# A change to a kernel

A Trainium2 kernel in Tile for eight cores. Each change is traced through the code before it is run; then its result is given, and at the end why.

## The inputs

From the reference program:

~~~python
kernel_name = 'mk_sandwich_d1_jaxref_r8_35c113'
~~~

The reference program's inputs, by name, type and shape, before any split over the cores:

~~~text
L0_attn_x: bfloat16 [2, 1024, 128]
L0_attn_Wq: bfloat16 [128, 128]
L0_attn_bq: bfloat16 [128]
L0_attn_Wk: bfloat16 [128, 128]
L0_attn_bk: bfloat16 [128]
L0_attn_Wv: bfloat16 [128, 128]
L0_attn_bv: bfloat16 [128]
L0_attn_Wo: bfloat16 [128, 128]
L0_attn_bo: bfloat16 [128]
L0_ffn_Wqkv: bfloat16 [6, 128, 3072]
L0_ffn_q_scale: bfloat16 [6, 64]
L0_ffn_k_scale: bfloat16 [6, 64]
L0_ffn_Wo: bfloat16 [6, 1024, 128]
L0_ffn_ln_g: bfloat16 [6, 128]
L0_ffn_ln_b: bfloat16 [6, 128]
L0_ffn_W1: bfloat16 [6, 128, 682]
L0_ffn_b1: bfloat16 [6, 682]
L0_ffn_W2: bfloat16 [6, 341, 128]
L0_ffn_b2: bfloat16 [6, 128]
~~~

## The kernel

This version passes the check below. Parts that the changes do not touch are left out, as marked.

~~~python
import numpy as np
import ml_dtypes
import concourse.bass as bass
import concourse.tile as tile
from concourse import mybir
BF = mybir.dt.bfloat16
F32 = mybir.dt.float32
I32 = mybir.dt.int32
A = mybir.AluOpType
AF = mybir.ActivationFunctionType
X = mybir.AxisListType.X
G = [list(range(8))]
DEPTH = 6
NEG = -1e30
def input_shard_spec():
    return {"L0_attn_x": (None, ("core_a", "core_b", "hbm"), None)}
def _consts():
    i = np.arange(32)[:, None]
    jj = np.arange(64)[None, :]
    ms = np.where((jj >= i) & (jj <= i + 32), 0.0, NEG)
    ms = np.tile(ms, (4, 1))
    ms0 = ms.copy()
# ... lines 23 to 31 left out
    for c in range(8):
        core[c, :, :64] = ms0 if c == 0 else ms
        core[c, :, 64:] = mt0 if c == 0 else mt
    p = np.arange(128)
    com = {}
    com["ident"] = np.eye(128)
    com["center"] = np.eye(128) - 1.0 / 128
    com["mean"] = np.full((128, 128), 1.0 / 128)
    com["idlo"] = np.eye(128) * (np.arange(128) < 64)
    com["idup"] = np.eye(128) * (np.arange(128) >= 64)
# ... lines 42 to 56 left out
    inv = 1.0 / 10000.0 ** (half / 64)
    fr = t[:, None] * inv[None]
    base = (half + 0.4 * 64) / (1.4 * 64)
    sc = base[None] ** ((t[:, None] - 512) / 16.0)
    cos, sin = np.cos(fr), np.sin(fr)
    cc = np.concatenate
    cos, sin = 256 * cos, 256 * sin
    rot = np.stack([
        8 * cc([cos * sc, cos * sc], 1), 8 * cc([-sin * sc, sin * sc], 1),
        cc([cos / sc, cos / sc], 1), cc([-sin / sc, sin / sc], 1)], 1)
    rot = rot.reshape(8, 128, 256).astype(np.float32)
    return core.astype(ml_dtypes.bfloat16), com, offs, rot
BIAS = {}
POOLW = ()
LAT = {"PE": .18, "ACT": .14, "DVE": .13, "POOL": .1, "SP": .1, "NOP": 0.0}
CLS = {"dq": 2, "tq": 3, "e": 2, "S": 4, "T": 4, "pt": 2, "O": 4, "sm": 3, "f": 2, "h": 4}
PAIR = ("S", "O")
NBANK, NPAIR = 7, 6
COLS = {"dq": 512, "tq": 64, "e": 64, "pt": 64, "ot": 64, "S": 24, "S0": 24, "F": 32, "O": 16, "tv": 512, "h": 384, "hb": 768, "wop0": 1024, "wop": 256, "f20": 200, "f2": 384, "f": 128, "var": 128}
class Unit:
    pass
class Graph:
    def __init__(self):
        self.units, self.wr, self.tid = [], {}, 0
    def unit(self, eng, dur, fn, r=(), w=(), alloc=(), free=(), cls=None, slots=0, tbl=None):
        un = Unit()
        un.eng, un.dur, un.fn, un.r, un.w, un.alloc, un.free, un.cls, un.slots, un.tbl = eng, dur, fn, list(r), list(w), list(alloc), list(free), cls, slots, tbl
        un.i = len(self.units)
        un.dummy, un.scale = False, 1
        un.tid, self.tid = self.tid, self.tid + 1
        self.units.append(un)
        for k in un.w:
            self.wr.setdefault(k, []).append(un)
        return un
    def schedule(self):
        for un in self.units:
            un.deps = [d for k in un.r for d in self.wr[k]]
# ... lines 94 to 110 left out
        for un in self.units:
            un.prio += 30.0 * (un.tbl == "P")
        for un in self.units:
            un.prio += BIAS.get(un.tid, 0.0)
        engs = ["PE", "ACT", "DVE", "POOL", "SP", "NOP"]
        free_at = {e: 0.0 for e in engs}
        ready = {e: [] for e in engs}
# ... lines 118 to 126 left out
        while n < len(self.units):
            best = None
            for e in engs:
                for un in ready[e]:
                    t = max(free_at[e] + (1.28 if un.tbl not in (None, "P", cur) else 0.0), un.rt)
                    pick = None
                    if un.alloc:
# ... lines 134 to 212 left out
def kernel(tc, ins, outs):
    nc = tc.nc
    v, s, g, te = nc.vector, nc.scalar, nc.gpsimd, nc.tensor
# ... lines 216 to 222 left out
    with st:
        cp = st.enter_context(tc.sbuf_pool(name="const", bufs=1))
# ... lines 225 to 228 left out
        def psum(b, nm, dt=F32, m=1):
            shape = [128, 512 if dt == F32 else 1024] if m == 1 else [128, 2, 512]
            return pa.tile(shape, dt, name=nm, tag=f"b{b}{m}", bufs=1, offset=2048 * b)
        def bank(name, dt=F32):
            turn[0] += 1
            return psum(turn[0] % 8, name, dt)
        small = bank
        xin = cp.tile([128, 2, 128], BF, name="xin")
        nc.sync.dma_start(out=xin[:], in_=ins["L0_attn_x"].rearrange("n p d -> p n d"))
        com = cp.tile([128, com_np.shape[1]], BF, name="com")
        nc.scalar.dma_start(out=com[:], in_=com_d[:, :])
        c_ = {k: com[:, o:o + n] for k, (o, n) in OFF.items()}
        wr = cp.tile([128, 4, 128], BF, name="wr")
        for n, nm in enumerate(["Wk", "Wv", "Wq", "Wo"]):
            nc.sync.dma_start(out=wr[:, n, :], in_=ins["L0_attn_" + nm][:, :])
        brow = cp.tile([128, 3, 128], BF, name="brow")
# ... lines 245 to 247 left out
        bq = cp.tile([128, 1], BF, name="bq")
        nc.sync.dma_start(out=bq[:], in_=ins["L0_attn_bq"][:].rearrange("(p o) -> p o", o=1))
        qs = cp.tile([128, 2, DEPTH, 64], BF, name="qs")
        nc.sync.dma_start(out=qs[:, 0], in_=ins["L0_ffn_q_scale"][:, :].rearrange("(o l) d -> o l d", o=1).to_broadcast([128, DEPTH, 64]))
        nc.sync.dma_start(out=qs[:, 1], in_=ins["L0_ffn_k_scale"][:, :].rearrange("(o l) d -> o l d", o=1).to_broadcast([128, DEPTH, 64]))
        wqkv = [cp.tile([128, 3072], BF, name=f"wqkv{i}") for i in range(3)]
        wo = [cp.tile([128, 8, 128], BF, name=f"wo{i}") for i in range(3)]
        w1 = [cp.tile([128, 2, 384], BF, name=f"w1_{i}") for i in range(3)]
        w2 = [cp.tile([128, 3, 128], BF, name=f"w2_{i}") for i in range(3)]
        lng = cp.tile([128, DEPTH], BF, name="lng")
        lnb = cp.tile([128, DEPTH], BF, name="lnb")
        bb = cp.tile([128, 384], BF, name="bb")
# ... lines 260 to 263 left out
        def load_a(l, j):
            nc.sync.dma_start(out=wqkv[l % 3][:, 1024 * j:1024 * j + 1024], in_=ins["L0_ffn_Wqkv"][l, :, 1024 * j:1024 * j + 1024])
        def load_o(l):
            nc.sync.dma_start(out=wo[l % 3][:], in_=ins["L0_ffn_Wo"][l].rearrange("(c p) d -> p c d", p=128))
        def load_f(l):
            nc.sync.dma_start(out=w1[l % 3][:, :, :341], in_=ins["L0_ffn_W1"][l].rearrange("p (h f) -> p h f", h=2))
            nc.sync.dma_start(out=w2[l % 3][:, 0:2, :], in_=ins["L0_ffn_W2"][l, 0:256].rearrange("(c p) d -> p c d", p=128))
            nc.sync.dma_start(out=w2[l % 3][:85, 2, :], in_=ins["L0_ffn_W2"][l, 256:341])
        pid_s = nc.sync.partition_id()
        core = cp.tile([128, 128], BF, name="core")
        nc.sync.dma_start(out=core[:], in_=core_d[bass.ds(pid_s, 1), :, :].rearrange("o p f -> p (o f)"))
        rot = cp.tile([128, 4, 64], F32, name="rot")
        nc.sync.dma_start(out=rot[:], in_=rot_d[bass.ds(pid_s, 1), :, :].rearrange("o p (f d) -> p (o f) d", f=4))
        for nm, t in (("ln_g", lng), ("ln_b", lnb)):
            nc.sync.dma_start(out=t[:], in_=ins["L0_ffn_" + nm][:, :].rearrange("l d -> d l"), allow_slow_non_contiguous=True)
        nc.sync.dma_start(out=bb[0:12, 0:341], in_=ins["L0_ffn_b1"][:, :].rearrange("l (h f) -> (l h) f", h=2))
        nc.sync.dma_start(out=bb[32:38, 0:128], in_=ins["L0_ffn_b2"][:, :])
        eps5 = cp.tile([128, 1], F32, name="eps5")
        v.memset(eps5[:], 1e-5)
        tiny = cp.tile([128, 1], F32, name="tiny")
        v.memset(tiny[:], 1e-30)
        row0 = c_["ident"][:, 0:1].to_broadcast([128, 128])
        evs = cp.tile([128, 8, 18], F32, name="evs")
        every = cp.tile([128, 8, 256], BF, name="every")
        eva = cp.tile([128, DEPTH, 2, 9, 1], BF, name="eva")
        evx = cp.tile([128, DEPTH, 2, 9, 1], BF, name="evx")
        evk = cp.tile([128, 2, 2, 9, 256], BF, name="evk")
        evh = cp.tile([128, DEPTH, 2, 9, 32], BF, name="evh")
        vt = [[cp.tile([128, 2, 8, 65], BF, name=f"vt{n}{i}") for i in range(2)] for n in range(2)]
        vp = [[cp.tile([128, 3, 8, 65], BF, name=f"vp{n}{i}") for i in range(2)] for n in range(2)]
        xbt = [[cp.tile([128, 161], BF, name=f"xb{n}{i}") for i in range(3)] for n in range(2)]
        vas = [cp.tile([128, 129], BF, name=f"va{n}") for n in range(2)]
        for t in vas:
            g.memset(t[:, 128:129], 1.0)
        for a in xbt:
            for t in a:
                g.memset(t[0:64, 160:161], 0.0)
                g.memset(t[64:128, 32:33], 0.0)
# ... lines 302 to 309 left out
        pid_v = v.partition_id()
        cc = st.enter_context(tc.collective(replica_groups=G, shared_outs=[t[:] for t in (evs, every, eva, evx, evk, evh)], sems=12 * DEPTH + 3))
        slot_of = {}
        def send(ev, src, key, pat="R p f -> S p R f"):
            slot_of[key] = cc.sems[len(slot_of)]
            return cc.remote_dma_broadcast_einops(ev, src, remote_sem=slot_of[key], repeat=pat)
        def arrive(ev, key, inc):
            cc.wait_inc(slot_of[key], inc, acquire=[ev])
        def rstd_tok(var, nm, w=2):
            t = wp.tile([128, w], F32, name=nm)
            s.activation(t[:], var, AF.Ln, bias=eps5[:])
            s.activation(t[:], t[:], AF.Exp, scale=-0.5)
            return t
        def ln_tok(src, dst, nm):
            mv = wp.tile([128, 2, 2], F32, name="mv")
            for n in range(2):
                bs = wp.tile([128, 6], F32, name="bs")
                v.bn_stats(bs[:], src(n))
                v.bn_aggr(mv[:, n], bs[:])
            r = rstd_tok(mv[:, :, 1], "rs" + nm)
            for n in range(2):
                v.tensor_scalar(dst(n), src(n), mv[:, n, 0:1], r[:, n:n + 1], A.subtract, A.mult)
        E_ = mybir.EngineType
        st.enter_context(tc.manual_schedule(engines={E_.PE, E_.Activation, E_.DVE, E_.Pool}))
        s.preload_act_table_set("natural_log_exp_and_others")
        xn = wp.tile([128, 2, 128], BF, name="xn")
        ln_tok(lambda n: xin[:, n, :], lambda n: xn[:, n, :], "a")
        wt = cp.tile([128, 4, 128], BF, name="wt")
        pt = small("pt", BF)
        for n in range(2):
            te.transpose(pt[:, n * 128:(n + 1) * 128], wr[:, n, :], c_["ident"])
        s.copy(wt[:, 0:2].rearrange("p a b -> p (a b)"), pt[:, :256])
        xnT = wp.tile([128, 256], BF, name="xnT")
        px = small("px", BF)
        for n in range(2):
            te.transpose(px[:, n * 128:(n + 1) * 128], xn[:, n, :], c_["ident"])
        v.tensor_copy(xnT[:], px[:, :256])
        kvs = wp.tile([128, 2, 9], F32, name="kvs")
        kv = [bank("kv") for _ in range(2)]
        kvp = [bank("kvp") for _ in range(2)]
        es = [wp.tile([128, 128], F32, name="phe") for _ in range(2)]
        rr = [wp.tile([128, 128], F32, name="phr") for _ in range(2)]
        pk = [wp.tile([128, 128], BF, name="pk") for _ in range(2)]
        kvm = [wp.tile([128, 8, 16], F32, name="kvm") for _ in range(2)]
        for n in range(2):
            te.matmul(kv[n][:, 0:256], row0, brow[:, 0:2, :].rearrange("o a b -> o (a b)"), start=True, stop=False)
            te.matmul(kv[n][:, 0:256], xnT[:, n * 128:(n + 1) * 128], wt[:, 0:2, :].rearrange("p a b -> p (a b)"), start=False, stop=True)
        for n in range(2):
            s.activation(es[n][:], kv[n][:, 0:128], AF.Exp)
            s.copy(vas[n][:, 0:128], kv[n][:, 128:256])
            v.tensor_scalar(rr[n][:], kv[n][:, 0:128], 0.0, None, A.max)
            v.scalar_tensor_tensor(pk[n][:], es[n][:], 1.0, rr[n][:], A.min, A.add)
            te.matmul(kvp[n][:, 0:129], pk[n][:], vas[n][:], start=True, stop=True)
        for n in range(2):
            v.tensor_tensor(kvm[n][:], kvp[n][:, 0:128].rearrange("p (h e) -> p e h", h=16), c_["bd"][:, None, :].to_broadcast([128, 8, 16]), A.mult)
            v.tensor_reduce(kvs[:, n, 0:8], kvm[n][:], X, A.add)
            s.copy(kvs[:, n, 8:9], kvp[n][:, 128:129])
        inc = send(evs[:], kvs[:].rearrange("p n f -> p (n f)"), "evs")
        arrive(evs[:], "evs", inc)
        pt2 = small("pt", BF)
        for n in range(2):
            te.transpose(pt2[:, n * 128:(n + 1) * 128], wr[:, 2 + n, :], c_["ident"])
        s.copy(wt[:, 2:4].rearrange("p a b -> p (a b)"), pt2[:, :256])
        bqf = cp.tile([128, 1], F32, name="bqf")
# ... lines 374 to 378 left out
        load_f(0)
        qp = small("qp")
        te.matmul(qp[:, 0:256], wt[:, 2, :], xnT[:], start=True, stop=True)
        e = wp.tile([128, 256], F32, name="phe2")
        r = wp.tile([128, 256], F32, name="phr2")
        phq = wp.tile([128, 256], BF, name="phq")
        s.activation(e[:], qp[:, 0:256], AF.Exp, bias=bqf[:])
        v.tensor_scalar(r[:], qp[:, 0:256], bqf[:], 0.0, A.add, A.max)
        v.scalar_tensor_tensor(phq[:], e[:], 1.0, r[:], A.min, A.add)
        tab = cp.tile([128, 4, DEPTH, 64], BF, name="tab")
        for l0, l1 in ((0, 1), (1, DEPTH)):
            for f in range(4):
                q_ = qs[:, f // 2, l0:l1].rearrange("p l (b d) -> p l b d", b=2)
                if f % 2:
                    q_ = q_[:, :, ::-1]
                g.tensor_tensor(tab[:, f, l0:l1].rearrange("p l (b d) -> p l b d", b=2), rot[:, f][:, None, :].to_broadcast([128, l1 - l0, 64]).rearrange("p l (b d) -> p l b d", b=2), q_, A.mult)
        lngf = cp.tile([128, DEPTH], F32, name="lngf")
        v.tensor_copy(lngf[:], lng[:])
        kvt = wp.tile([128, 2, 9], F32, name="kvt")
        v.tensor_reduce(kvt[:].rearrange("p n f -> p (n f)"), evs[:].rearrange("p r f -> p f r"), X, A.add)
        kbd, zbd = [], []
        for n in range(2):
            k_ = wp.tile([128, 16, 8], BF, name="kbd")
            v.tensor_tensor(k_[:], kvt[:, n, None, 0:8].to_broadcast([128, 16, 8]), c_["bd"][:, :, None].to_broadcast([128, 16, 8]), A.mult)
            z_ = wp.tile([128, 16], BF, name="zbd")
            s.mul(z_[:], c_["bd"], kvt[:, n, 8:9])
            kbd.append(k_)
            zbd.append(z_)
        x1 = cp.tile([128, 2, 128], F32, name="x1")
        lat = wp.tile([128, 2, 128], F32, name="lat")
        aos = [bank("ao"), bank("ao")]
        lo2 = bank("lo")[:, 0:288].rearrange("p (n f) -> p n f", n=2)
        lob = wp.tile([128, 2, 128], BF, name="lob")
        for n in range(2):
            te.matmul(aos[n][:, 0:128], row0, brow[:, 2, :], start=True, stop=False)
        for n in range(2):
            te.matmul(lo2[:, n, 0:128], phq[:, n * 128:(n + 1) * 128], kbd[n][:].rearrange("p a b -> p (a b)"), start=True, stop=True)
            te.matmul(lo2[:, n, 128:144], phq[:, n * 128:(n + 1) * 128], zbd[n][:], start=True, stop=True)
        nr = wp.tile([128, 2, 16], F32, name="nr")
        v.tensor_scalar(nr[:], lo2[:, :, 128:144], 1e-6, None, A.add)
        v.reciprocal(nr[:], nr[:])
        v.tensor_tensor(lob[:].rearrange("p n (h e) -> p n h e", h=16), lo2[:, :, 0:128].rearrange("p n (h e) -> p n h e", h=16), nr[:, :, :, None].to_broadcast([128, 2, 16, 8]), A.mult)
        pt = small("pt", BF)
        for n in range(2):
            te.transpose(pt[:, n * 128:(n + 1) * 128], lob[:, n, :], c_["ident"])
        lot = wp.tile([128, 2, 128], BF, name="lot")
        v.tensor_copy(lot[:].rearrange("p a b -> p (a b)"), pt[:, 0:256])
        for n in (1, 0):
            te.matmul(aos[n][:, 0:128], lot[:, n, :], wt[:, 3, :], start=False, stop=True)
        mvs = wp.tile([128, 4, 2], F32, name="mvs")
        rsd = wp.tile([128, 4], F32, name="rsd")
        x0 = wp.tile([128, 2, 128], BF, name="x0")
        def stat(src, k):
            bs = wp.tile([128, 6], F32, name="bs2", bufs=4)
            v.bn_stats(bs[:], src)
            v.bn_aggr(mvs[:, k], bs[:])
            s.activation(rsd[:, k:k + 1], mvs[:, k, 1:2], AF.Ln, bias=eps5[:])
            s.activation(rsd[:, k:k + 1], rsd[:, k:k + 1], AF.Exp, scale=-0.5)
        def norm(dst, src, k):
            v.tensor_scalar(dst, src, mvs[:, k, 0:1], rsd[:, k:k + 1], A.subtract, A.mult)
        stat(aos[1][:, 0:128], 1)
        stat(aos[0][:, 0:128], 0)
        norm(lat[:, 1], aos[1][:, 0:128], 1)
        v.tensor_tensor(x1[:, 1], lat[:, 1], xin[:, 1], A.add)
        stat(x1[:, 1], 3)
        norm(lat[:, 0], aos[0][:, 0:128], 0)
        v.tensor_tensor(x1[:, 0], lat[:, 0], xin[:, 0], A.add)
        norm(x0[:, 1], x1[:, 1], 3)
        stat(x1[:, 0], 2)
        x1p = cp.tile([128, 2, 128], F32, name="x1p")
# ... lines 449 to 451 left out
        XF = [cp.tile([128, 161], BF, name=f"XF{n}") for n in range(2)]
        def lo_(t):
            return t[0:64, 32:160]
        def up_(t):
            return t[64:128, 32:160] if any(t is y for y in XF) else t[64:128, 33:161]
        def op_(t):
            return t[:, 32:160]
        for n in (1, 0):
            if n == 0:
                norm(x0[:, 0], x1[:, 0], 2)
            pt = small("ptf", BF)
            te.transpose(pt[:, 0:128], x0[:, n, :], c_["ident"])
            v.tensor_copy(up_(xbt[n][0]), pt[64:128, 0:128])
            s.copy(lo_(xbt[n][0]), pt[0:64, 0:128])
        G_ = Graph()
        TT, TS = v.tensor_tensor, v.tensor_scalar
        wt_ = {}
        def W_(key, shape, dt, name, bufs):
            if key not in wt_:
                wt_[key] = wp.tile(shape, dt, name=name, bufs=bufs)
            return wt_[key]
        xbs = {}
        def X_(l, st, n):
            if (l, st) == (DEPTH, "a"):
                return XF[n]
            return xbt[n][(2 * l + (st == "b")) % 3]
        pm = {}
        GR = ((0, 4), (4, 8))
        def layer(l):
            wl = [[("la", l, j)] if l else [] for j in range(3)]
            wb, wf = ([("lo", l)], [("lw", l)]) if l else ([], [])
            G_.tid = 100
            W, wo_, w1_, w2_ = wqkv[l % 3], wo[l % 3], w1[l % 3], w2[l % 3]
            u = G_.unit
            last = l == DEPTH - 1
            def tile_(n):
                N = (l, n)
                vt_, vp_ = vt[n][l % 2], vp[n][l % 2]
                QT = lambda: W_(("qT", N), [128, 8, 128], BF, f"qT{n}", 2)
                KT = lambda: W_(("kT", N), [128, 8, 160], BF, f"kT{n}", 2)
                xa = lambda: op_(X_(l, "a", n))
                xd = [("x", l, "a", n), ("xh", l, "a", n)]
                def norms(hf):
                    K = (l, n, hf)
                    for i in range(2):
                        def f(bk, i=i):
                            d = pm["dq", K, i] = psum(bk[0], "dq")
                            for c in range(4):
                                cc = hf * 8 + i * 4 + c
                                te.matmul(d[:, c * 128:(c + 1) * 128], W[:, cc * 128:(cc + 1) * 128], xa(), start=True, stop=True)
                        u("PE", .22, f, r=xd + wl[hf], w=[("dq", K, i)], alloc=[("dq", K, i)], cls="dq", slots=8)
                        def f(bk, i=i):
                            sq = W_(("sq", K, i), [128, 4, 128], BF, f"sq{n}", 4)
                            s.activation(sq[:].rearrange("p a b -> p (a b)"), pm["dq", K, i][:], AF.Square, scale=256.0)
                        u("ACT", .48, f, r=[("dq", K, i)], w=[("sq", K)], free=[("dq", K, i)])
                    def f(bk):
                        ss = pm["ss", K] = psum(bk[0], "ss")
                        for c in range(8):
                            te.matmul(ss[:, 2 * c:2 * c + 2], wt_["sq", K, c // 4][:, c % 4], c_["two"], start=True, stop=True)
                    u("PE", .35, f, r=[("sq", K)], w=[("ss", K)], alloc=[("ss", K)], cls="sm", slots=16)
                    def f(bk):
                        y = W_(("y", K), [128, 16], F32, f"y{n}{hf}", 2)
                        s.activation(y[:], pm["ss", K][:, 0:16], AF.Ln, bias=tiny[:])
                    u("ACT", .18, f, r=[("ss", K)], w=[("y1", K)], free=[("ss", K)], tbl="E")
                    def f(bk):
                        s.activation(wt_["y", K][:], wt_["y", K][:], AF.Exp, scale=-0.5)
                    u("ACT", .11, f, r=[("y1", K)], w=[("y", K)], tbl="E")
                def rope(hf, gi):
                    K = (l, n, hf)
                    R = (l, n, hf, gi)
                    c0, c1 = GR[gi]
                    m = c1 - c0
                    h = 2 * m
                    TA, TB = tab[:, 2 * hf, l], tab[:, 2 * hf + 1, l]
                    def f(bk):
                        t = pm["tq", R] = psum(bk[0], "tq")
                        o = hf * 1024 + c0 * 128
                        te.matmul(t[:, 0:m * 128], xa(), W[:, o:o + m * 128], start=True, stop=True)
                    u("PE", .04 + .055 * m, f, r=xd + wl[hf], w=[("tq", R)], alloc=[("tq", R)], cls="tq", slots=2)
                    def f(bk):
                        qn = W_(("qn", R), [128, 8, 64], BF, "qn", 5)
                        v.scalar_tensor_tensor(qn[:, 0:h], wt_["y", K][:, 2 * c0:2 * c1, None].to_broadcast([128, h, 64]), 1e12 / 256.0, pm["tq", R][:, 0:h * 64].rearrange("p (h d) -> p h d", h=h), A.min, A.mult)
                    u("DVE", .06 + .133 * m, f, r=[("tq", R), ("y", K)], w=[("qn", R)], free=[("tq", R)])
                    def f(bk):
                        uu = W_(("u", R), [128, 8, 64], BF, "u", 5)
                        TT(uu[:, 0:h], wt_["qn", R][:, 0:h], TA[:, None, :].to_broadcast([128, h, 64]), A.mult)
                    u("DVE", .06 + .067 * m, f, r=[("qn", R)], w=[("u", R)])
                    def f(bk):
                        w = W_(("w", R), [128, 8, 64], BF, "w", 5)
                        (g.tensor_tensor if hf == 0 else TT)(w[:, 0:h].rearrange("p h (b d) -> p h b d", b=2), wt_["qn", R][:, 0:h].rearrange("p h (b d) -> p h b d", b=2)[:, :, ::-1], TB[:, None, :].to_broadcast([128, h, 64]).rearrange("p h (b d) -> p h b d", b=2), A.mult)
                    if hf == 0:
                        u("POOL", .07 + .29 * m, f, r=[("qn", R)], w=[("w", R)])
                    else:
                        u("DVE", .06 + .067 * m, f, r=[("qn", R)], w=[("w", R)])
                    if False:
                        def f(bk):
                            a = W_(("a", R), [128, 8, 64], BF, "a", 4)
                            g.tensor_tensor(a[:, 0:h], wt_["u", R][:, 0:h], wt_["w", R][:, 0:h], A.add)
                        u("POOL", .07 + .29 * m, f, r=[("u", R), ("w", R)], w=[("a", R)])
                        def f(bk):
                            e = pm["e", R] = psum(bk[0], "e", BF)
                            af = wt_["a", R][:].rearrange("p h d -> p (h d)")
                            for c in range(m):
                                te.transpose(e[:, c * 128:(c + 1) * 128], af[:, c * 128:(c + 1) * 128], c_["ident"])
                        u("PE", .066 * m, f, r=[("a", R)], w=[("e", R)], alloc=[("e", R)], cls="e", slots=2 * m)
                    else:
                        def f(bk):
                            e = pm["e", R] = psum(bk[0], "e")
                            uf, wf = wt_["u", R][:].rearrange("p h d -> p (h d)"), wt_["w", R][:].rearrange("p h d -> p (h d)")
                            for c in range(m):
                                te.matmul(e[:, c * 128:(c + 1) * 128], uf[:, c * 128:(c + 1) * 128], c_["ident"], start=True, stop=False)
                                te.matmul(e[:, c * 128:(c + 1) * 128], wf[:, c * 128:(c + 1) * 128], c_["ident"], start=False, stop=True)
                        u("PE", .125 * m, f, r=[("u", R), ("w", R)], w=[("e", R)], alloc=[("e", R)], cls="e", slots=4 * m)
                    def f(bk):
                        dst = QT()[:, c0:c1] if hf == 0 else KT()[:, c0:c1, 32:160]
                        s.copy(dst, pm["e", R][:, 0:m * 128].rearrange("p (c t) -> p c t", c=m))
# ... lines 568 to 570 left out
                        def f(bk, k=k):
                            t = pm["tv", N, k] = psum(bk[0], "tv")
                            te.matmul(t[:], xa(), W[:, 2048 + k * 512:2048 + (k + 1) * 512], start=True, stop=True)
                        u("PE", .27, f, r=xd + wl[2], w=[("tv", N, k)], alloc=[("tv", N, k)], cls="tq", slots=2)
                        def f(bk, k=k):
                            s.copy(vt_[:, :, 4 * k:4 * k + 4, 0:64], pm["tv", N, k][:].rearrange("p (c r d) -> p r c d", c=4, r=2))
                        u("ACT", .48, f, r=[("tv", N, k)], w=[("v", N)], free=[("tv", N, k)])
                    def f(bk):
                        t = pm["tw", N] = psum(bk[0], "tw")
                        Wr = W[:, 2048:3072].rearrange("p (c r d) -> p r c d", c=8, r=2)
                        for r in range(2):
                            te.matmul(t[64 * r:64 * r + 64, :].rearrange("p (c d) -> p c d", c=8), X_(l, "a", n)[:, 0:64], Wr[:, r], start=True, stop=True, skip_group_check=True)
                    u("PE", .48, f, r=xd + wl[2] + [("xw", l, n)], w=[("tw", N)], alloc=[("tw", N)], cls="tq", slots=4)
                    def f(bk):
                        s.copy(vp_[:, 0, :, 0:64], pm["tw", N][:].rearrange("p (c d) -> p c d", c=8))
                    u("ACT", .48, f, r=[("tw", N)], w=[("vh", N)], free=[("tw", N)])
                    def f(bk):
                        for d0, d1, sl, s0, r in ((0, 64, 1, 32, 0), (64, 128, 1, 32, 1), (0, 64, 2, 64, 0), (64, 128, 2, 0, 1)):
                            nc.sync.dma_start(out=vp_[d0:d1, sl], in_=vt_[s0:s0 + d1 - d0, r])
                    u("SP", .8, f, r=[("v", N)], w=[("vp0", N)])
                    u("NOP", 2.0, None, r=[("vp0", N)], w=[("vp", N)])
                def vv(r, w, c):
                    R = slice(64 * r, 64 * r + 64)
                    if (r, w) in ((0, 1), (1, 3)):
                        return vt_[R, r, c]
                    return vp_[R, {0: 0, 2: 1}.get(w, 2), c]
# ... lines 597 to 601 left out
                def ksend(gi):
                    c0, c1 = GR[gi]
                    m = c1 - c0
                    def f(bk):
                        ks = W_(("ksend", N), [128, 8, 32], BF, f"ksend{n}", 2)
                        g.tensor_copy(ks[:, c0:c1], KT()[:, c0:c1, 128:160])
                    u("POOL", .07 + .035 * m, f, r=[("qk", (l, n, 1, gi))], w=[("ks", N)])
                for gi in range(2):
                    ksend(gi)
                def f(bk):
                    inc = send(evk[:, l % 2, n, 1:9], wt_["ksend", N][:].rearrange("p a b -> p (a b)"), ("k", N))
                    arrive(evk[:, l % 2, n, 1:9], ("k", N), inc)
# ... lines 614 to 616 left out
                def f(bk):
                    v.tensor_copy(KT()[:, :, 0:32], evk[:, l % 2, n, bass.ds(pid_v, 1), :].rearrange("p o (a b) -> p (o a) b", b=32))
                u("DVE", .2, f, r=[("evk", N)], w=[("kh", N)])
                vee()
                def att(gi):
# ... lines 622 to 624 left out
                    MS, MT = core[:, 0:64], core[:, 64:128]
                    def f(bk):
                        qT, kT = QT(), KT()
                        S = pm["S", Ng] = psum(bk[0], "S", m=2)
                        for r in range(2):
                            te.matmul(S[:, r, 0:m * 64].rearrange("p (c k) -> p c k", c=m), c_["ident"], MS[:, None, :].to_broadcast([128, m, 64]), start=True, stop=True)
                        for c in range(m):
                            for w in range(1, 4):
                                for r in range(2):
                                    o = 32 * w
                                    te.matmul(S[32 * w:32 * w + 32, r, c * 64:c * 64 + 64], qT[64 * r:64 * r + 64, c0 + c, o:o + 32], kT[64 * r:64 * r + 64, c0 + c, o:o + 64], start=False, stop=True, skip_group_check=True)
                    u("PE", .10 + .12 * m, f, r=[("qk", (l, n, 0, gi)), ("qk", (l, n, 1, gi))], w=[("S0", Ng)], alloc=[("S", Ng)], cls="S", slots=4 + 12 * m)
                    def f(bk):
                        qT, kT, S = QT(), KT(), pm["S", Ng]
                        for c in range(m):
                            for r in range(2):
                                te.matmul(S[0:32, r, c * 64:c * 64 + 64], qT[64 * r:64 * r + 64, c0 + c, 0:32], kT[64 * r:64 * r + 64, c0 + c, 0:64], start=False, stop=True, skip_group_check=True)
                    u("PE", .02 + .05 * m, f, r=[("S0", Ng), ("kh", N)], w=[("S", Ng)], slots=4 * m)
                    def f(bk):
                        mp = W_(("mp", Ng), [128, 2, 4], BF, "mp", 4)
                        v.tensor_reduce(mp[:, :, 0:m], pm["S", Ng][:, :, 0:m * 64].rearrange("p r (c k) -> p r c k", c=m), X, A.max, negate=True)
                    u("DVE", .06 + .134 * m, f, r=[("S", Ng)], w=[("mp", Ng)])
                    def f(bk):
                        for r in range(2):
                            te.matmul(pm["S", Ng][:, r, 0:m * 64].rearrange("p (c k) -> p c k", c=m), c_["ident"], wt_["mp", Ng][:, r, 0:m, None].to_broadcast([128, m, 64]), start=False, stop=True, skip_group_check=True)
                    u("PE", .03 + .06 * m, f, r=[("mp", Ng)], w=[("F", Ng)], slots=4)
                    def f(bk):
                        P_ = W_(("P", Ng), [128, 4, 2, 64], BF, "P", 4)
                        s.activation(P_[:, 0:m].rearrange("p c r k -> p r c k"), pm["S", Ng][:, :, 0:m * 64].rearrange("p r (c k) -> p r c k", c=m), AF.Exp)
                    u("ACT", .05 + .107 * m, f, r=[("F", Ng)], w=[("P", Ng)], free=[("S", Ng)], tbl="E")
                    def f(bk):
                        pt = pm["pt", Ng] = psum(bk[0], "ptp", BF)
                        for c in range(m):
                            te.transpose(pt[:, c * 128:(c + 1) * 128], wt_["P", Ng][:, c].rearrange("p r k -> p (r k)"), c_["ident"])
                    u("PE", .066 * m, f, r=[("P", Ng)], w=[("pt", Ng)], alloc=[("pt", Ng)], cls="pt", slots=2 * m)
                    def f(bk):
                        PT = W_(("PT", Ng), [128, 4, 128], BF, "PT", 4)
                        (s.copy if pte == "ACT" else v.tensor_copy)(PT[:, 0:m].rearrange("p c t -> p (c t)"), pm["pt", Ng][:, 0:m * 128])
                    pte = "DVE"
                    u(pte, .05 + .071 * m, f, r=[("pt", Ng)], w=[("PT", Ng)], free=[("pt", Ng)])
                    def f(bk):
                        O = pm["O", Ng] = psum(bk[0], "O", m=2)
                        PT = wt_["PT", Ng]
                        for c in range(m):
                            for w in range(4):
                                for r in range(2):
                                    te.matmul(O[32 * w:32 * w + 32, r, c * 65:c * 65 + 65], PT[64 * r:64 * r + 64, c, 32 * w:32 * w + 32], vv(r, w, c0 + c), start=(c == 0), stop=True, skip_group_check=True)
                    u("PE", .16 * m, f, r=[("PT", Ng), ("v", N), ("vp", N), ("vh", N)], w=[("O", Ng)], alloc=[("O", Ng)], cls="O", slots=16 * m)
                    def f(bk):
                        rd = W_(("rd", Ng), [128, 2, 4, 1], F32, "rd", 4)
                        v.reciprocal(rd[:, :, 0:m], pm["O", Ng][:, :, 0:m * 65].rearrange("p r (c d) -> p r c d", d=65)[:, :, :, 64:65])
                    u("DVE", .1, f, r=[("O", Ng)], w=[("rd", Ng)])
                    def f(bk):
                        On = W_(("On", Ng), [128, 4, 2, 64], BF, "On", 4)
                        TT(On[:, 0:m].rearrange("p c r d -> p r c d"), pm["O", Ng][:, :, 0:m * 65].rearrange("p r (c d) -> p r c d", d=65)[:, :, :, 0:64], wt_["rd", Ng][:, :, 0:m].to_broadcast([128, 2, m, 64]), A.mult)
                    u("DVE", .06 + m * .134, f, r=[("rd", Ng)], w=[("On", Ng)], free=[("O", Ng)])
                    def f(bk):
                        ot = pm["ot", Ng] = psum(bk[0], "ot", BF)
                        On = wt_["On", Ng][:].rearrange("p c r d -> p (c r d)")
                        for c in range(m):
                            te.transpose(ot[:, c * 128:(c + 1) * 128], On[:, c * 128:(c + 1) * 128], c_["ident"])
                    u("PE", .066 * m, f, r=[("On", Ng)], w=[("ot", Ng)], alloc=[("ot", Ng)], cls="e", slots=2 * m)
                    def f(bk):
                        OT = W_(("OT", Ng), [128, 4, 128], BF, "OT", 4)
                        (s.copy if ote == "ACT" else v.tensor_copy)(OT[:, 0:m].rearrange("p c t -> p (c t)"), pm["ot", Ng][:, 0:m * 128])
                    ote = "DVE" if gi == 1 else "ACT"
                    u(ote, .05 + m * (.107 if ote == "ACT" else .071), f, r=[("ot", Ng)], w=[("OT", Ng)], free=[("ot", Ng)])
                for gi in range(2):
                    att(gi)
                def f(bk):
                    wop = pm["wop", N] = psum(bk[0], "wop")
                    x = X_(l, "a", n)
                    te.matmul(wop[:, 0:128], c_["idlo"], x[:, 32:160], start=True, stop=False)
                    te.matmul(wop[:, 0:128], c_["idup"], x[:, 33:161], start=False, stop=False)
                    for c in range(4):
                        te.matmul(wop[:, 0:128], wo_[:, c, :], wt_["OT", (l, n, c // 4)][:, c % 4, :], start=False, stop=False)
                u("PE", .37, f, r=xd + wb + [("OT", (l, n, 0))], w=[("wop0", N)], alloc=[("wop", N)], cls="sm", slots=12)
                def f(bk):
                    for c in range(4, 8):
                        te.matmul(pm["wop", N][:, 0:128], wo_[:, c, :], wt_["OT", (l, n, c // 4)][:, c % 4, :], start=False, stop=(c == 7))
                u("PE", .26, f, r=[("wop0", N), ("OT", (l, n, 1))], w=[("wop", N)], slots=8)
                def put(src, c0, st, l2, key, bkey):
                    def f(bk):
                        v.tensor_copy(up_(X_(l2, st, n)), pm[key][64:128, c0:c0 + 128])
                    u("DVE", .2, f, r=[key], w=[("x", l2, st, n), ("xu", l2, st, n)])
                    def f(bk):
                        s.copy(lo_(X_(l2, st, n)), pm[key][0:64, c0:c0 + 128])
                    u("ACT", .16, f, r=[key, ("xu", l2, st, n)], w=[("x", l2, st, n)], free=[bkey])
                put(None, 0, "b", l, ("wop", N), ("wop", N))
                halo("b", l, n)
                def f(bk):
                    ff = pm["f", N] = psum(bk[0], "f")
                    te.matmul(ff[:, 0:128], c_["center"], op_(X_(l, "b", n)), start=True, stop=True)
                u("PE", .07, f, r=[("x", l, "b", n), ("xh", l, "b", n)], w=[("f", N)], alloc=[("f", N)], cls="f", slots=2)
                def f(bk):
                    xsq = W_(("xsq", N), [128, 128], BF, "xsq", 2)
                    s.activation(xsq[:], pm["f", N][:, 0:128], AF.Square)
                u("ACT", .16, f, r=[("f", N)], w=[("xsq", N)])
                def f(bk):
                    te.matmul(pm["f", N][:, 128:256], c_["mean"], wt_["xsq", N][:], start=True, stop=True)
                u("PE", .07, f, r=[("xsq", N)], w=[("var", N)], slots=2)
                def f(bk):
                    rs = W_(("rs", N), [128, 128], F32, "rsf", 2)
                    s.activation(rs[:], pm["f", N][:, 128:256], AF.Ln, bias=eps5[:])
                u("ACT", .25, f, r=[("var", N)], w=[("rs0", N)], tbl="E")
                def f(bk):
                    s.activation(wt_["rs", N][:], wt_["rs", N][:], AF.Exp, scale=-0.5)
                u("ACT", .20, f, r=[("rs0", N)], w=[("rs", N)], tbl="E")
                def f(bk):
                    xn = W_(("xn", N), [128, 128], BF, "xnf", 2)
                    v.scalar_tensor_tensor(xn[:], pm["f", N][:, 0:128], lngf[:, l:l + 1], wt_["rs", N][:], A.mult, A.mult)
                u("DVE", .26, f, r=[("rs", N)], w=[("xn", N)], free=[("f", N)])
                for i in (1, 0):
                    def f(bk, i=i):
                        hh = pm["h", N, i] = psum(bk[0], "h")
                        for c in range(3):
                            te.matmul(hh[:, c * 128:(c + 1) * 128], bb[:, c * 128:(c + 1) * 128], c_["ident"][:, 2 * l + i:2 * l + i + 1].to_broadcast([128, 128]), start=(c == 0), stop=False, skip_group_check=True)
                            te.matmul(hh[:, c * 128:(c + 1) * 128], w1_[:, i, c * 128:(c + 1) * 128], lnb[:, l:l + 1].to_broadcast([128, 128]), start=False, stop=False, skip_group_check=True)
                    u("PE", .40, f, r=[("f", N)] + wf, w=[("hb", N, i)], alloc=[("h", N, i)], cls="h", slots=12)
                for i in (1, 0):
                    def f(bk, i=i):
                        for c in range(3):
                            te.matmul(pm["h", N, i][:, c * 128:(c + 1) * 128], w1_[:, i, c * 128:(c + 1) * 128], wt_["xn", N][:], start=False, stop=True, skip_group_check=True)
                    u("PE", .20, f, r=[("xn", N), ("hb", N, i)], w=[("h", N, i)], slots=6)
                def f(bk):
                    ge = W_(("ge", N), [128, 384], BF, "ge", 2)
                    s.activation(ge[:], pm["h", N, 1][:, 0:384], AF.Gelu)
                u("ACT", .37, f, r=[("h", N, 1)], w=[("ge", N)], free=[("h", N, 1)], tbl="G")
                u("ACT", 1.28, None, r=[("ge", N)], w=[("pre", N)], tbl="P")
                def f(bk):
                    pr = W_(("pr", N), [128, 384], BF, "pr", 2)
                    TT(pr[:], pm["h", N, 0][:, 0:384], wt_["ge", N][:], A.mult)
                u("DVE", .47, f, r=[("ge", N), ("h", N, 0)], w=[("pr", N)], free=[("h", N, 0)])
                def f(bk):
                    f2 = pm["f2", N] = psum(bk[0], "f2")
                    x = X_(l, "b", n)
                    te.matmul(f2[:, 0:128], c_["idlo"], x[:, 32:160], start=True, stop=False)
                    te.matmul(f2[:, 0:128], c_["idup"], x[:, 33:161], start=False, stop=False)
                    te.matmul(f2[:, 0:128], bb[:, 0:128], c_["ident"][:, 32 + l:33 + l].to_broadcast([128, 128]), start=False, stop=False)
                u("PE", .2, f, r=[("x", l, "b", n), ("xh", l, "b", n)], w=[("f20", N)], alloc=[("f2", N)], cls="sm", slots=6)
                def f(bk):
                    for c in range(3):
                        te.matmul(pm["f2", N][:, 0:128], w2_[:, c, :], wt_["pr", N][:, c * 128:(c + 1) * 128], start=False, stop=(c == 2))
                u("PE", .2, f, r=[("pr", N), ("f20", N)], w=[("f2", N)], slots=6)
                put(None, 0, "a", l + 1, ("f2", N), ("f2", N))
                if not last:
                    halo("a", l + 1, n)
            tile_(1)
            tile_(0)
        def halo(st, l, n):
            u = G_.unit
            K = ("halo", l, st, n)
            ev = eva if st == "a" else evx
            def f(bk):
                inc = send(ev[64:128, l, n, 1:9], X_(l, st, n)[64:128, 160:161], K)
                arrive(ev[64:128, l, n, 1:9], K, inc)
            u("POOL", .30, f, r=[("xu", l, st, n)], w=[(K, 0)])
            u("SP", .01, None, r=[(K, 0)], w=[(K, 1)])
            u("NOP", .2, None, r=[(K, 1)], w=[K])
            def f(bk):
                v.tensor_copy(X_(l, st, n)[64:128, 32:33], ev[64:128, l, n, bass.ds(pid_v, 1), :].rearrange("p o f -> p (o f)"))
            u("DVE", .07, f, r=[K], w=[("xh", l, st, n)])
            if st == "b":
                return
            def f(bk):
                inc = send(evh[:, l, n, 1:9], X_(l, st, n)[:, 128:160], ("w", K))
                arrive(evh[:, l, n, 1:9], ("w", K), inc)
            u("POOL", .30, f, r=[("x", l, st, n), (K, 0)], w=[("xw0", l, n)])
            u("SP", .18, None, r=[("xw0", l, n)], w=[("xw2", l, n)])
            u("NOP", .7, None, r=[("xw2", l, n)], w=[("xw1", l, n)])
            def f(bk):
                v.tensor_copy(X_(l, st, n)[:, 0:32], evh[:, l, n, bass.ds(pid_v, 1), :].rearrange("p o f -> p (o f)"))
            u("DVE", .07, f, r=[("xw1", l, n)], w=[("xw", l, n)])
        def loads(l):
            u = G_.unit
# ... lines 800 to 810 left out
        def fin():
            u = G_.unit
            K = ("fin",)
            half = {1: 0, 0: 1}
            def tr(n):
                def f(bk):
                    if n == 1:
                        pm[K] = psum(bk[0], "fin")
                    m = half[n]
                    for j in range(2):
                        te.matmul(pm[K][64 * m:64 * m + 64, j * 128:(j + 1) * 128], XF[n][:, 32 + j:160:2], c_["ident"], start=True, stop=True, skip_group_check=True)
                return f
            u("PE", .15, tr(1), r=[("x", DEPTH, "a", 1)], w=[("fin", 0)], alloc=[K], cls="f", slots=4)
            u("PE", .15, tr(0), r=[("x", DEPTH, "a", 0), ("fin", 0)], w=[("fin", 1)], slots=4)
            def f(bk):
                bs = wt_["fbs"] = wp.tile([128, 2, 6], F32, name="fbs")
                mv = wt_["fmv"] = wp.tile([128, 2, 2], F32, name="fmv")
                for j in range(2):
                    v.bn_stats(bs[:, j], pm[K][:, j * 128:(j + 1) * 128])
                    v.bn_aggr(mv[:, j], bs[:, j])
            u("DVE", .7, f, r=[("fin", 1)], w=[("fin", 2)])
            def f(bk):
                t = wt_["frs"] = wp.tile([128, 2], F32, name="frs")
                s.activation(t[:], wt_["fmv"][:, :, 1], AF.Ln, bias=eps5[:])
                s.activation(t[:], t[:], AF.Exp, scale=-0.5)
            u("ACT", .4, f, r=[("fin", 2)], w=[("fin", 3)], tbl="E")
            def f(bk):
                fs = wp.tile([128, 2, 128], F32, name="fs")
                ob = wt_["ob"] = wp.tile([128, 2, 128], BF, name="ob")
                for j in range(2):
                    TS(fs[:, j], pm[K][:, j * 128:(j + 1) * 128], wt_["fmv"][:, j, 0:1], wt_["frs"][:, j:j + 1], A.subtract, A.mult)
                TT(ob[:], fs[:], x1p[:], A.add)
            u("DVE", .9, f, r=[("fin", 3)], w=[("fin", 4)], free=[K])
            def f(bk):
                inc = send(every[:], wt_["ob"][:].rearrange("p a b -> p (a b)"), K)
                arrive(every[:], K, inc)
            u("POOL", .35, f, r=[("fin", 4)], w=[("fin", 5)])
            def f(bk):
                for n, eng in ((1, nc.sync), (0, nc.scalar)):
                    m = half[n]
                    eng.dma_start(out=out[n].rearrange("(r p t) d -> p r (t d)", r=8, t=2), in_=every[64 * m:64 * m + 64])
# ... lines 852 to 873 left out
~~~

## The check

Each version is built for the chip and then run in the instruction-level simulator with its race detector on. The run must end, and the outputs must be finite and agree with the reference within bounds. A version can fail by a data race, a semaphore race, a deadlock, NaN or inf, wrong values, a read of memory that it has not written, or a refusal by the build. The simulator fills memory that was never written with NaN and refuses most reads of bytes that still belong to an earlier tile. Tile gives a tile its slot at its first write; tiles of one tag take their slots in the order in which the code first writes them, while other ready work may be reordered; a deadlock over slots is found when the kernel is built.

## Change 1, to the kernel above

~~~diff
--- before.py
+++ after.py
@@ -72,7 +72,7 @@
 CLS = {"dq": 2, "tq": 3, "e": 2, "S": 4, "T": 4, "pt": 2, "O": 4, "sm": 3, "f": 2, "h": 4}
 PAIR = ("S", "O")
 NBANK, NPAIR = 7, 6
-COLS = {"dq": 512, "tq": 64, "e": 64, "pt": 64, "ot": 64, "S": 24, "S0": 24, "F": 32, "O": 16, "tv": 512, "h": 384, "hb": 768, "wop0": 1024, "wop": 256, "f20": 200, "f2": 384, "f": 128, "var": 128}
+COLS = {"dq": 512, "tq": 64, "e": 64, "pt": 64, "ot": 64, "S": 24, "S0": 24, "F": 32, "O": 16, "tv": 512, "h": 384, "hb": 384, "wop0": 1024, "wop": 256, "f20": 200, "f2": 384, "f": 128, "var": 128}
 class Unit:
     pass
 class Graph:
@@ -394,6 +394,8 @@
                 g.tensor_tensor(tab[:, f, l0:l1].rearrange("p l (b d) -> p l b d", b=2), rot[:, f][:, None, :].to_broadcast([128, l1 - l0, 64]).rearrange("p l (b d) -> p l b d", b=2), q_, A.mult)
         lngf = cp.tile([128, DEPTH], F32, name="lngf")
         v.tensor_copy(lngf[:], lng[:])
+        lnbf = cp.tile([128, DEPTH], F32, name="lnbf")
+        v.tensor_copy(lnbf[:], lnb[:])
         kvt = wp.tile([128, 2, 9], F32, name="kvt")
         v.tensor_reduce(kvt[:].rearrange("p n f -> p (n f)"), evs[:].rearrange("p r f -> p f r"), X, A.add)
         kbd, zbd = [], []
@@ -491,6 +493,8 @@
                 KT = lambda: W_(("kT", N), [128, 8, 160], BF, f"kT{n}", 2)
                 xa = lambda: op_(X_(l, "a", n))
                 xd = [("x", l, "a", n), ("xh", l, "a", n)]
+                def sqe(hf, i):
+                    return "ACT"
                 def norms(hf):
                     K = (l, n, hf)
                     for i in range(2):
@@ -502,8 +506,11 @@
                         u("PE", .22, f, r=xd + wl[hf], w=[("dq", K, i)], alloc=[("dq", K, i)], cls="dq", slots=8)
                         def f(bk, i=i):
                             sq = W_(("sq", K, i), [128, 4, 128], BF, f"sq{n}", 4)
-                            s.activation(sq[:].rearrange("p a b -> p (a b)"), pm["dq", K, i][:], AF.Square, scale=256.0)
-                        u("ACT", .48, f, r=[("dq", K, i)], w=[("sq", K)], free=[("dq", K, i)])
+                            if sqe(hf, i) == "ACT":
+                                s.activation(sq[:].rearrange("p a b -> p (a b)"), pm["dq", K, i][:], AF.Square, scale=256.0)
+                            else:
+                                v.scalar_tensor_tensor(sq[:].rearrange("p a b -> p (a b)"), pm["dq", K, i][:], 65536.0, pm["dq", K, i][:], A.mult, A.mult)
+                        u(sqe(hf, i), .48 if sqe(hf, i) == "ACT" else .6, f, r=[("dq", K, i)], w=[("sq", K)], free=[("dq", K, i)])
                     def f(bk):
                         ss = pm["ss", K] = psum(bk[0], "ss")
                         for c in range(8):
@@ -714,33 +721,34 @@
                 halo("b", l, n)
                 def f(bk):
                     ff = pm["f", N] = psum(bk[0], "f")
-                    te.matmul(ff[:, 0:128], c_["center"], op_(X_(l, "b", n)), start=True, stop=True)
+                    te.matmul(ff[:, 0:128], op_(X_(l, "b", n)), c_["ident"], start=True, stop=True)
                 u("PE", .07, f, r=[("x", l, "b", n), ("xh", l, "b", n)], w=[("f", N)], alloc=[("f", N)], cls="f", slots=2)
                 def f(bk):
-                    xsq = W_(("xsq", N), [128, 128], BF, "xsq", 2)
-                    s.activation(xsq[:], pm["f", N][:, 0:128], AF.Square)
-                u("ACT", .16, f, r=[("f", N)], w=[("xsq", N)])
-                def f(bk):
-                    te.matmul(pm["f", N][:, 128:256], c_["mean"], wt_["xsq", N][:], start=True, stop=True)
-                u("PE", .07, f, r=[("xsq", N)], w=[("var", N)], slots=2)
-                def f(bk):
-                    rs = W_(("rs", N), [128, 128], F32, "rsf", 2)
-                    s.activation(rs[:], pm["f", N][:, 128:256], AF.Ln, bias=eps5[:])
-                u("ACT", .25, f, r=[("var", N)], w=[("rs0", N)], tbl="E")
-                def f(bk):
-                    s.activation(wt_["rs", N][:], wt_["rs", N][:], AF.Exp, scale=-0.5)
-                u("ACT", .20, f, r=[("rs0", N)], w=[("rs", N)], tbl="E")
-                def f(bk):
-                    xn = W_(("xn", N), [128, 128], BF, "xnf", 2)
-                    v.scalar_tensor_tensor(xn[:], pm["f", N][:, 0:128], lngf[:, l:l + 1], wt_["rs", N][:], A.mult, A.mult)
-                u("DVE", .26, f, r=[("rs", N)], w=[("xn", N)], free=[("f", N)])
+                    bs = W_(("bn", N), [128, 8], F32, "bnf", 4)
+                    v.bn_stats(bs[:, 0:6], pm["f", N][:, 0:128])
+                    v.bn_aggr(bs[:, 6:8], bs[:, 0:6])
+                u("DVE", .35, f, r=[("f", N)], w=[("bn", N)])
+                def f(bk):
+                    rs = W_(("rs", N), [128, 1], F32, "rsf", 4)
+                    g.tensor_scalar(rs[:], wt_["bn", N][:, 7:8], 1e-5, -0.5, A.add, A.pow)
+                u("POOL", .15, f, r=[("bn", N)], w=[("rs", N)])
+                def f(bk):
+                    xt = W_(("xt", N), [128, 128], BF, "xtf", 4)
+                    TS(xt[:], pm["f", N][:, 0:128], wt_["bn", N][:, 6:7], wt_["rs", N][:], A.subtract, A.mult)
+                u("DVE", .2, f, r=[("rs", N)], w=[("xt", N)])
+                def f(bk):
+                    te.matmul(pm["f", N][:, 128:256], wt_["xt", N][:], c_["ident"], start=True, stop=True)
+                u("PE", .07, f, r=[("xt", N)], w=[("var", N)], slots=2)
+                def f(bk):
+                    xn = W_(("xn", N), [128, 128], BF, "xnf", 4)
+                    TS(xn[:], pm["f", N][:, 128:256], lngf[:, l:l + 1], lnbf[:, l:l + 1], A.mult, A.add)
+                u("DVE", .2, f, r=[("var", N)], w=[("xn", N)], free=[("f", N)])
                 for i in (1, 0):
                     def f(bk, i=i):
                         hh = pm["h", N, i] = psum(bk[0], "h")
                         for c in range(3):
                             te.matmul(hh[:, c * 128:(c + 1) * 128], bb[:, c * 128:(c + 1) * 128], c_["ident"][:, 2 * l + i:2 * l + i + 1].to_broadcast([128, 128]), start=(c == 0), stop=False, skip_group_check=True)
-                            te.matmul(hh[:, c * 128:(c + 1) * 128], w1_[:, i, c * 128:(c + 1) * 128], lnb[:, l:l + 1].to_broadcast([128, 128]), start=False, stop=False, skip_group_check=True)
-                    u("PE", .40, f, r=[("f", N)] + wf, w=[("hb", N, i)], alloc=[("h", N, i)], cls="h", slots=12)
+                    u("PE", .20, f, r=[("f", N)] + wf, w=[("hb", N, i)], alloc=[("h", N, i)], cls="h", slots=6)
                 for i in (1, 0):
                     def f(bk, i=i):
                         for c in range(3):
~~~

### Trace

1. Hunks, in order.
- `COLS`: `"hb"` goes from 768 to 384, a number for the scheduler.
- `lnbf`: new [128, 6] F32 const tile, copied from `lnb` on VectorE.
- `sqe`: new helper that always returns "ACT".
- Square unit: branches on `sqe`; touches `sq` and the `dq` bank.
- FFN norm: `ff` becomes a transpose by matmul. New tiles are `bn` (tag `bnf`), `xt` (`xtf`) and a [128,1] `rs` (`rsf`, 4 slots). `xn` gets 4 slots. `xsq`, the mean matmul and the Ln/Exp pair go.
- `hb`: the three `lnb` matmuls go; slots 12 to 6.

2. `COLS["hb"]`. The unit issued six matmuls of 128 columns, which is 768; it now issues three, which is 384. The constant follows the code. Its use lies in `schedule`, partly left out. PE units still write the keys `f`, `var` and `hb`, so no new PE key appears.

3. `lnbf`. Who writes `lnb` before `v.tensor_copy(lnbf[:], lnb[:])`? The loop `for nm, t in (("ln_g", lng), ("ln_b", lnb))` loads all of [128, 6] by DMA, in the same way as `lng`, which is copied one line above. The name matches the later read `lnbf[:, l:l + 1]`, l = 0..5. Tile orders the copy after the DMA, and the layer reads come later in VectorE's program.

4. `sqe`. For hf = 0, 1 and i = 0, 1 it returns "ACT", so the duration stays .48 and the same Square is issued. The else branch would take two PSUM tensor inputs, and the Trainium skill's PSUM page says VectorE reads the second as zeros. That branch is never traced. The closure takes `hf` from the argument of `norms` and `i` from its default.

5. `te.matmul(ff[:, 0:128], op_(X_(l, "b", n)), c_["ident"], ...)`. `op_` is [:, 32:160], so the stationary operand is 128 features by 128 tokens in bf16. The product is X.T @ I, that is 128 tokens by 128 features in F32, 512 bytes of a 2 KiB bank. The upper features are stored at 33:161 and read at 32:160, so the one-token shift is kept. Column 32 of the upper half comes from the halo; the unit still waits on `("xh", l, "b", n)`. Both put units write the key `("x", l, "b", n)`, and `deps` takes every writer of a key.

6. Statistics. `bn_stats(bs[:, 0:6], pm["f", N][:, 0:128])` reduces over features for each token, which is the LayerNorm axis. `bn_aggr(bs[:, 6:8], bs[:, 0:6])` puts the mean in column 6 and the variance in column 7: `stat` and `norm` use index 0 as mean and 1 as variance. The same tile is read and written, but the column ranges 0:6 and 6:8 do not overlap. A read after write on VectorE needs a semaphore; Tile emits it from the tile accesses. All eight columns are written before anything reads them.

7. `g.tensor_scalar(rs[:], wt_["bn", N][:, 7:8], 1e-5, -0.5, A.add, A.pow)`. Does GpSimd touch PSUM here? No: `bn` and `rs` both come from `wp`, the SBUF work pool. Is pow legal there? The Trainium skill does not say; no printed line refuses it, and both scalars are immediates. The value is (var + 1e-5)^-0.5 with var at or above zero, so it is finite and equals the former exp(-0.5 ln(var + eps)).

8. `xt`. `TS(xt[:], f[:, 0:128], bn[:, 6:7], rs[:], A.subtract, A.mult)` has one PSUM tensor and two F32 pointer scalars. The Vector page requires the two scalars to share a dtype, and they do. Its unit lists only `("rs", N)`; that unit depends on `("bn", N)`, which depends on `("f", N)`, so the order is transitive, and Tile tracks the data as well.

9. Second matmul into the same bank: stationary `xt` (tokens by features), moving identity, giving features by tokens in columns 128:256. `start=True` clears the bank's bits, not data. Are columns 0:128 still needed? Their last reader is `xt`, whose output this matmul consumes, so TensorE cannot write the bank while VectorE reads the tokens. Nothing accumulates into 0:128 afterwards.

10. `xn` = f[:, 128:256] * lngf + lnbf, with features on partitions and two F32 scalars. It frees the bank after the last read. The free has not moved ahead of a reader.

11. Does dropping the `lnb` matmuls lose a term? Before, h = b1 + W1.T lnb + W1.T (g·x̂). Now `xn` holds g·x̂ + b, and W1.T of that gives the same sum; lnb enters once. In `hb`, c = 0 has `start=True` and clears the bank; c = 1 and 2 meet clear bits and overwrite their own columns; the later `w1_` matmuls find set bits and add. All 384 columns are seeded, as before. `wf` remains a dependency of `hb`, and the h unit depends on `hb`, so the weight load still precedes the use.

12. Removed units and their waits. `xsq` and `rs0` had no other printed reader. Ln and Exp leave ScalarE; Gelu and the "P" unit stay, and the next Ln or Exp is still marked "E".

13. Slots. With `bnf`, `rsf`, `xtf` and `xnf` at 4, the tiles for l = 0, n = 1 and 0, fill two; layer 1 fills four; the first tile of layer 2 reuses a slot from layer 0. The readers of `bn` and `rs` are the `xt` unit, of `xt` the transpose, and of `xn` the h matmuls; layer 2 follows these in its own chain. The former depth was 2, so no order got tighter. PSUM: the new units allocate no bank while holding `f`, so no bank cycle arises.

14. Space. `xsq` returns 512 B and `rsf` 1008 B; `xtf` takes 1024 B, `xnf` 512 more, `bnf` 128, `lnbf` 24. The net before padding is 168 B, which is small.

15. GpSimd order. Could `rs` sit behind an `arrive` that needs it? Each halo `send` precedes its `arrive` in one function, and the unit order comes from one shared graph for all cores. The send for layer l needs only data before that norm, so no cycle across cores appears.

16. Rounding. `xt` is one added bf16 rounding, while the centred square in bf16 is gone; the difference is of the usual bf16 size.

17. Weighing. No printed fault was found. The riskiest new access is the second write into the `f` bank, closed by `r=[("xt", N)]`; the remaining doubt is pow on GpSimd, with the builder's rule unseen. The forecast is a pass.

Verdict before the run: it passes the check (chance of passing: 82 in 100).

### Result

The version was refused by the build.

~~~text
AssertionError: tensor_scalar on nc.gpsimd: op0=add and op1=pow must each be one of bypass, add, subtract, mult, max, min, is_equal, is_gt, is_ge, is_le, is_lt, the Pool engine's TENSOR_SCALAR op set (neuron-cc: NCC_IXCG966 "Instruction engine check failed (Pool)"; a bit-vector op pair is a Vector-engine-only form there, NCC_IBIR766). not_equal and the bit-vector ops run on nc.vector.tensor_scalar; divide, pow, mod and abs_max on neither engine's tensor_scalar
~~~

## Trying a fix

The build refuses `g.tensor_scalar(rs[:], wt_["bn", N][:, 7:8], 1e-5, -0.5, A.add, A.pow)`. In the message, op0=add is in the Pool engine's set and op1=pow is not; the message adds that pow runs on neither engine's `tensor_scalar`, so moving the line to VectorE cannot help. Step 7 of the trace took pow as legal, and step 17 kept it only as a doubt. The change set this off when it replaced the Ln and Exp pair of the FFN norm. No other printed line uses `A.pow`. A repair must supply (var + 1e-5)^-0.5 in the [128, 1] tile `rs`. ScalarE's Ln with bias `eps5`, then Exp with scale -0.5, gives it, as `stat` and `fin` already do. The unit must therefore be booked on "ACT" with `tbl="E"`, so that the schedule counts the table set after Gelu.

~~~diff
--- before.py
+++ after.py
@@ -731,6 +731,7 @@
                 def f(bk):
                     rs = W_(("rs", N), [128, 1], F32, "rsf", 4)
-                    g.tensor_scalar(rs[:], wt_["bn", N][:, 7:8], 1e-5, -0.5, A.add, A.pow)
-                u("POOL", .15, f, r=[("bn", N)], w=[("rs", N)])
+                    s.activation(rs[:], wt_["bn", N][:, 7:8], AF.Ln, bias=eps5[:])
+                    s.activation(rs[:], rs[:], AF.Exp, scale=-0.5)
+                u("ACT", .4, f, r=[("bn", N)], w=[("rs", N)], tbl="E")
                 def f(bk):
                     xt = W_(("xt", N), [128, 128], BF, "xtf", 4)
~~~

Both activations are forms that the passing kernel already builds, on a tile of the same shape and dtype, so the refusal goes. The keys and the number of units stay, and no tile or bank is added. The per-token norm, with its matmul transposes and the folded `lnbf`, remains. The new risk is a changed order on ScalarE and its table sets, partly in left-out scheduler lines. A second fault could still show after the build, but none is visible in the printed code. Chance of passing: 88 in 100.

The patched version passed the check.

The run confirms that the refusal is gone and the outputs agree, though not on a chip. The patch cures the fault for the check, but gives up having `rs` off ScalarE: Ln and Exp return, on one value per token. The "must" about the "ACT" booking with `tbl="E"` is unproven, since no run tested it alone. The forecast's "a tile of the same shape" is inexact: `stat` works on [128, 1] slices of the [128, 4] tile `rsd`.

## Why change 1 failed

The deciding rule comes from the message alone: both ops of a Pool tensor_scalar are tested against a fixed set while the kernel is built, also when the scalars are immediates, as here. Before the change, the FFN norm formed the power with two ScalarE activations and gave Pool no op to test. The patched version again forms it on ScalarE, so the refused form is replaced, not hidden.

On a chip. The build refuses this version, so no program exists and nothing reaches a chip.

The trace in hindsight. Step 7 went wrong. It quoted the right line and asked "Is pow legal there?", then closed with "no printed line refuses it, and both scalars are immediates". That rests on the absence of a rule: whether the scalars are immediates says nothing of the op.

The printed code gave a warning. Every op passed to a printed Pool arithmetic call is `A.mult` or `A.add`, always in `g.tensor_tensor`; no printed line of the kernel before the change uses `A.pow` or `g.tensor_scalar`. The call was thus new in both engine form and op, and deserved the main weight.

Step 17 named pow as "the remaining doubt" yet ranked the second write into the `f` bank as riskiest. Step 13 names the `xt` unit as the only reader of `bn`, but the `rs` unit reads column 7 of it as well; this is harmless, since the `xt` unit waits for `rs`. Step 14 is right, and its sum holds: -512 - 1008 + 1024 + 512 + 128 + 24 = 168 bytes.

To carry over. When a change moves arithmetic onto `nc.gpsimd` or `nc.vector`, check each op against the op set of that instruction on that engine: pow is in neither engine's tensor_scalar, while Ln followed by Exp with a scale of -0.5 on ScalarE forms the same inverse root.
